# Start-up reordering: early PE matmuls, zeroing of the odd half of agg moved to Pool and Vector, and the first chunks' candidate work rearranged

A Trainium2 kernel in raw Bass, reviewed for correctness before it was run.

## The reference

~~~python
import numpy as np
import jax
import jax.numpy as jnp
def _softmax(x, axis=-1):
    return jax.nn.softmax(x, axis=axis)
def _gelu(x):
    return jax.nn.gelu(x, approximate=True)
def _silu(x):
    return jax.nn.silu(x)
def _sigmoid(x):
    return jax.nn.sigmoid(x)
def _layernorm(x, axis=-1, eps=1e-05):
    m = jnp.mean(x, axis=axis, keepdims=True)
    v = jnp.var(x, axis=axis, keepdims=True)
    return (x - m) / jnp.sqrt(v + eps)
def _scatter_add(tgt, idx, src, axis=0):
    return tgt.at[idx].add(src)
def _segment_sum(src, seg, n):
    return jax.ops.segment_sum(src, seg, n)
kernel_name = 'mk_gnn_preln_d1_gnn_r8_fca230'
def setup_inputs(seed: int=0):
    np.random.seed(seed)
    _w = jnp.asarray
    def _rec_inputs():
        import jax
        import jax.numpy as jnp
        _gk = jax.random.key(seed)
        x = -0.000202 + 1 * jax.random.normal(jax.random.fold_in(_gk, 1), (6250, 64), jnp.float32)
        _s = jax.random.randint(jax.random.fold_in(_gk, 2), (100000,), 0, 6250, jnp.int32)
        _d = jax.random.randint(jax.random.fold_in(_gk, 3), (100000,), 0, 6250, jnp.int32)
        _loop = jnp.arange(6250, dtype=jnp.int32)
        src = jnp.concatenate([_s, _d, _loop])
        dst = jnp.concatenate([_d, _s, _loop])
        _o = jnp.argsort(dst, stable=True)
        src = src[_o]
        dst = dst[_o]
        edge_attr_64 = -5.16925e-05 + 1.00005 * jax.random.normal(jax.random.fold_in(_gk, 11), (206250, 64), jnp.float32)
        return (x, src, dst, edge_attr_64)
    x, src, dst, edge_attr_64 = _rec_inputs()
    def _L0_gnn_setup():
        import jax, jax.numpy as jnp
        import numpy as np
        N_NODES = 12500
        N_EDGES = 200000
        D = 64
        key = jax.random.key(seed)
        ks = jax.random.split(key, 7)
        x = jax.random.normal(ks[0], (N_NODES, D), dtype=jnp.float32)
        edge_index = jax.random.randint(ks[1], (2, N_EDGES), 0, N_NODES, dtype=jnp.int64)
        edge_attr = jax.random.normal(ks[2], (N_EDGES, D), dtype=jnp.float32)
        s = 1.0 / np.sqrt(D)
        W1 = jax.random.normal(ks[3], (D, D), dtype=jnp.float32) * s
        b1 = jnp.zeros((D,), dtype=jnp.float32)
        W2 = jax.random.normal(ks[4], (D, D), dtype=jnp.float32) * s
        b2 = jnp.zeros((D,), dtype=jnp.float32)
        return {'x': x, 'edge_index': edge_index, 'edge_attr': edge_attr, 'W1': W1, 'b1': b1, 'W2': W2, 'b2': b2}
    _L0_gnn_all = _L0_gnn_setup()
    _L0_gnn_in = {k: v for k, v in _L0_gnn_all.items() if k in ('W1', 'b1', 'W2', 'b2')}
    del _L0_gnn_all
    return {'x': x, 'src': src, 'dst': dst, 'edge_attr_64': edge_attr_64, 'L0_gnn_W1': _L0_gnn_in['W1'], 'L0_gnn_b1': _L0_gnn_in['b1'], 'L0_gnn_W2': _L0_gnn_in['W2'], 'L0_gnn_b2': _L0_gnn_in['b2']}
def reference(x, src, dst, edge_attr_64, L0_gnn_W1, L0_gnn_b1, L0_gnn_W2, L0_gnn_b2):
    import jax
    import jax.numpy as jnp
    def _L0_gnn_ref(x, edge_index, edge_attr, W1, b1, W2, b2):
        import jax, jax.numpy as jnp
        import numpy as np
        N_NODES = 12500
        N_EDGES = 200000
        D = 64
        src = edge_index[0]
        dst = edge_index[1]
        msg = jax.nn.relu(x[src] + edge_attr)
        agg = jax.ops.segment_sum(msg, dst, num_segments=x.shape[0])
        h = x + agg
        h = jax.nn.relu(h @ W1 + b1)
        return h @ W2 + b2
    edge_index = jnp.stack([src, dst])
    h = jnp.maximum(_layernorm(x, axis=-1), 0.0)
    x = x + _L0_gnn_ref(h, edge_index, edge_attr_64, L0_gnn_W1, L0_gnn_b1, L0_gnn_W2, L0_gnn_b2)
    return x
_drawn_inputs = setup_inputs
def setup_inputs(seed=0):
    import zlib
    import numpy as np
    out = dict(_drawn_inputs(seed))
    spreads = {'L0_gnn_b1': (0.0, 0.8), 'L0_gnn_b2': (0.0, 0.8)}
    factors = {}
    for name, (base, spread) in spreads.items():
        noise = np.random.default_rng([zlib.crc32(name.encode()), seed]).standard_normal(out[name].shape)
        drawn = base * np.exp(spread * noise) if base else spread * noise
        out[name] = jnp.asarray(drawn.astype(out[name].dtype))
    for name, factor in factors.items():
        out[name] = (out[name] * factor).astype(out[name].dtype)
    return out
~~~

## The kernel before

This version passed the check below.

Parts that the change does not touch are left out, as marked.

~~~python
from contextlib import ExitStack
import numpy as np
import concourse.bass as bass
from concourse import mybir
from concourse.alu_op_type import AluOpType as ALU
ACT = mybir.ActivationFunctionType
F32 = mybir.dt.float32
I32 = mybir.dt.int32
U8 = mybir.dt.uint8
AX_X = mybir.AxisListType.X
P = 128
D = 64
EPS = 1e-5
ROW_BYTES = 4 * D
N_NODES = 6250
N_EDGES = 206250
NODES_PER_PART = -(-N_NODES // P)
NODES_PAD = NODES_PER_PART * P
GROUP = 7
N_GROUPS = NODES_PER_PART // GROUP
assert N_GROUPS * GROUP == NODES_PER_PART
TILES_PER_CHUNK = 13
CHUNK = TILES_PER_CHUNK * P
N_CHUNKS = -(-N_EDGES // CHUNK)
EDGES_PAD = N_CHUNKS * CHUNK
SLOTS = 4
PAIR = 2
PAIRS = SLOTS // PAIR
TURNS = N_CHUNKS // SLOTS
assert TURNS * SLOTS == N_CHUNKS
MARGIN = 8
WIN = 64
AGG_COLS = MARGIN + NODES_PAD + WIN
BLOCK = 64
ENDS = 2
SEGMENT_STEPS = 3
N_BLOCKS = NODES_PAD // BLOCK
BANK = 512
TURN_ROWS = (4, GROUP - 4)
TURNS_BESIDE = ((0, 1), (2, 3), (4, 5), (6,))
FIRST_HALF = 4
NEAR_CHUNKS, FAR_CHUNKS = slice(0, 3 * SLOTS), slice(3 * SLOTS, N_CHUNKS)
PART = 192
FIRST_PART_TURN = 2
LOOP_PARTS = TURNS - FIRST_PART_TURN
LOOP_NODES = LOOP_PARTS * PART
LAST_NODES = 6048
END_PARTS = ((LOOP_NODES, LAST_NODES), (LAST_NODES, NODES_PAD))
END_COLS = NODES_PAD - LOOP_NODES
PENULT, LAST = LOOP_PARTS, LOOP_PARTS + 1
N_PARTS = LOOP_PARTS + len(END_PARTS)
PARTS = [(k * PART, (k + 1) * PART) for k in range(LOOP_PARTS)] + list(END_PARTS)
LAST_CHUNK = -(-LAST_NODES * N_EDGES // (N_NODES * CHUNK)) + 1
assert LOOP_NODES < LAST_NODES and N_CHUNKS - SLOTS < LAST_CHUNK < N_CHUNKS
WEIGHT_LOADS = 9
PE_MAX = 4
END_LATE = 3
END_EARLY = TILES_PER_CHUNK - END_LATE
CHUNKS_FREE = 2
CANDS_FREE = CHUNKS_FREE * PE_MAX
CAND = GROUP
ROWS_AT = (28, 16)
ROWS_A_LOAD = 16
ROW_TILES = (TURNS - 1) * PAIRS * sum(ROWS_AT) // P
def row_chunk(k):
    half = -(-P * (k + 1) // sum(ROWS_AT)) - 1
    return half // PAIRS + 1, half % PAIRS * PAIR + (k + 1) % PAIR
ROW_CHUNKS = [row_chunk(k) for k in range(ROW_TILES)]
PE_SPARED = ROW_CHUNKS[2::5]
assert (TURNS - 1, SLOTS - 1) not in ROW_CHUNKS and len(set(ROW_CHUNKS)) == ROW_TILES
assert len(PE_SPARED) % PE_MAX == 0
KEY_BLOCKS = N_GROUPS
KEYS_BEHIND = 1
POOL_LOW = 3
NEAR_GROUPS = sum(len(g) for g in TURNS_BESIDE[:3])
PAIRED = -(-GROUP // 2)
CAND_BANKS = 4
F16 = mybir.dt.float16
BF16 = mybir.dt.bfloat16
SCALE = 2048.0
assert D ** 0.5 * SCALE < 65504
ROUND = 1.5 * 2.0 ** 23
def pe_tiles(t, u):
    return PE_MAX - int((t, u) in PE_SPARED) if (t, u) != (0, 0) else 0
def row_tiles(t, u):
    return int((t, u) in ROW_CHUNKS)
def pool_tiles(t, u):
    return TILES_PER_CHUNK - pe_tiles(t, u) - row_tiles(t, u)
def pe_before(t, u, i=0):
    return sum(pe_tiles(c // SLOTS, c % SLOTS) for c in range(t * SLOTS + u)) + i
def pool_through(t, u):
    return sum(pool_tiles(k, u) for k in range(t + 1))
def rows_through(t, u):
    return P * (sum(k <= t for k, slot in ROW_CHUNKS if slot == u))
def row_before(k):
    t, u = ROW_CHUNKS[k]
    before = [turn for turn, slot in ROW_CHUNKS[:k] if slot == u]
    return before[-1] * SLOTS + u if before else None
def cand_bank(t, u, i):
    return pe_before(t, u, i) % CAND_BANKS
def bank_uses_before(t, u, i):
    before = pe_before(t, u, i)
    return before - CAND_BANKS + 1 if before >= CAND_BANKS else None
def row_share(t, h, edges):
    begin = ((t - 1) * PAIRS + h) * sum(ROWS_AT) + (ROWS_AT[0] if edges else 0)
# ... lines 106 to 108 left out
def build(nc, x_nodes, x_cols, x_t, src_t, src_rows, src_keys, src_cands, dst_t, base_t, edges_t, w1, b1, w2, b2, out):
    h_table = nc.dram_tensor("h_table", [NODES_PAD, D], F32, kind="Internal").ap()
    h_bytes = h_table.rearrange("n d -> (n d)").bitcast(U8)
    h_store = h_table.rearrange("(a p b) d -> p a (b d)", a=N_GROUPS, p=P)
    key_table = nc.dram_tensor("key_table", [P, P * PE_MAX], F16, kind="Internal").ap()
    with ExitStack() as ctx:
        def sb(name, shape, dt=F32):
            return ctx.enter_context(nc.sbuf_tensor(name, shape, dt))
        def sem(name):
            return ctx.enter_context(nc.semaphore(name))
        x_c = sb("x_c", [2 * D, N_GROUPS * PAIRED * P])
        h_a = sb("h_a", [P, NODES_PER_PART, D])
        centring = sb("centring", [2 * D, 2 * D])
        edge_sum = x_c[:, 0:TILES_PER_CHUNK * D].rearrange("p (r d) -> p r d", d=D)
        x_sq = sb("x_sq", [P, NODES_PER_PART, D])
        part_x = sb("part_x", [2 * D, PART // 2])
        part_z1 = sb("part_z1", [2 * D, PART // 2])
        part_out = sb("part_out", [2 * D, PART // 2])
        end_x = sb("end_x", [2 * D, END_COLS // 2])
        end_z1 = sb("end_z1", [2 * D, END_COLS // 2])
        end_out = sb("end_out", [2 * D, END_COLS // 2])
        near_sum = sb("near_sum", [P, TILES_PER_CHUNK])
        near_mean = sb("near_mean", [P, TILES_PER_CHUNK])
        near_ssq = sb("near_ssq", [P, TILES_PER_CHUNK])
        near_std = sb("near_std", [P, TILES_PER_CHUNK])
# ... lines 134 to 210 left out
        ps_edge = ctx.enter_context(nc.psum_tensor("ps_edge", [P, 2 * BANK], F32))
        ps = [ctx.enter_context(nc.psum_tensor(f"ps{i}", [P, BANK], F32)) for i in range(2)] + \
            [ps_edge[:, i * BANK:(i + 1) * BANK] for i in range(2)]
        edge_near = ps_edge[:, 0:TILES_PER_CHUNK * D].rearrange("p (r d) -> p r d", d=D)
        ps_cand = [ctx.enter_context(nc.psum_tensor(f"ps_cand{i}", [P, BANK], F32)) for i in range(CAND_BANKS)]
        wide_bank = ps_cand[:CAND_BANKS - 1] + ps
        group_bank = [bank[:, 0:GROUP * D].rearrange("p (b d) -> p b d", d=D) for bank in wide_bank]
        keys_bank = ps_cand[CAND_BANKS - 1]
        x_loaded = [sem(f"x_loaded{g}") for g in range(N_GROUPS)]
        meta_loaded = sem("meta_loaded")
        keys_loaded = sem("keys_loaded")
        near_centred = sem("near_centred")
        near_squared = sem("near_squared")
        near_summed = sem("near_summed")
        near_std_ready = sem("near_std_ready")
        centring_made = sem("centring_made")
        part_loaded = sem("part_loaded")
        second_begun = sem("second_begun")
        store_begun = sem("store_begun")
        part_ends_made = sem("part_ends_made")
        weights_loaded = sem("weights_loaded")
        consts_made = sem("consts_made")
        iota_made = sem("iota_made")
        odd_half_zeroed = sem("odd_half_zeroed")
        ident_made = sem("ident_made")
        dve_step = sem("dve_step")
        centred = sem("centred")
        squared = sem("squared")
        summed_sq = sem("summed_sq")
# ... lines 240 to 246 left out
        flag_ready = sem("flag_ready")
        keys_made = sem("keys_made")
        keys_stored = sem("keys_stored")
        row_picked = sem("row_picked")
# ... lines 251 to 300 left out
        def slot_rows(t, u):
            shift = 1 - row_tiles(t, u)
            return gath_wide[u][:, shift:shift + TILES_PER_CHUNK, :]
        def gather_rows(rows, idx, tiles, signal, released=None):
            for r in range(tiles):
                if released is not None and r in released:
                    nc.gpsimd.wait_ge(cands_ready, released[r])
                nc.gpsimd.indirect_dma_start(
                    out=rows[:, r, :], out_offset=None, in_=h_table,
# ... lines 310 to 368 left out
        def _(sp):
            sp.dma_start(x_c[:, x_piece(1)], x_cols[:, x_piece(1)]).then_inc(x_loaded[1], 16)
            sp.dma_start(idx_all[:, 0:SLOTS, :], src_t[:, 0:SLOTS, :]).then_inc(first_idx_loaded, 16)
            for g in range(3, N_GROUPS, 2):
                sp.dma_start(x_c[:, x_piece(g)], x_cols[:, x_piece(g)]).then_inc(x_loaded[g], 16)
            sp.dma_start(src_k[:, :], src_keys).then_inc(keys_loaded, 16)
            for h in range(PAIRS):
                sp.dma_start(edge_pair[h][:, :, :, :], edges_t[:, h * PAIR:(h + 1) * PAIR, :, :]
                             ).then_inc(edge_loaded[h], 16)
            for g in range(N_GROUPS):
                sp.wait_ge(h_ready, g + 1)
                sp.dma_start(h_store[:, g, :], h_a[:, group_rows(g), :].rearrange("p b d -> p (b d)")
                             ).then_inc(h_stored, 16)
            sp.wait_ge(keys_made, 1)
            sp.dma_start(key_table, key_h[:, :]).then_inc(keys_stored, 16)
            sp.wait_ge(keys_stored, 16)
            for h in range(1, PAIRS):
# ... lines 386 to 417 left out
            sp.dma_start(idx_all[:, SLOTS:, :], src_t[:, SLOTS:, :]).then_inc(late_idx_loaded, 16)
            sp.dma_start(row_idx[:, :], src_rows).then_inc(row_idx_loaded, 16)
            for half in range(2):
                rows = slice(half * D, (half + 1) * D)
# ... lines 422 to 425 left out
            sp.dma_start(end_x[:, :], x_t[:, LOOP_NODES // 2:]).then_inc(weights_loaded, 16)
            sp.wait_ge(row_at_made, 1)
            sp.wait_ge(h_stored, 16 * N_GROUPS)
            for t in range(1, FIRST_PART_TURN + 1):
# ... lines 430 to 468 left out
                sp.wait_ge(again_stored, 16 * N_PARTS)
            sp.wait_ge(out_stored, 16 * N_PARTS)
        @block.gpsimd
        def _(pool):
            nc.gpsimd.iota(iota_i[:, :], [[1, P]], base=0, channel_multiplier=0).then_inc(iota_made, 1)
            nc.gpsimd.iota(iota_p[:, :], [[0, 1]], base=0, channel_multiplier=1).then_inc(iota_made, 1)
            nc.gpsimd.iota(key_iota_i[:, :], [[P, KEY_BLOCKS]], base=0, channel_multiplier=1).then_inc(iota_made, 1)
            part_ends = part_ends_i[:, :].rearrange("p (t u) -> p t u", u=SLOTS)
            nc.gpsimd.iota(part_ends[:, :, 0:1], [[PART, TURNS], [0, 1]], base=-PART, channel_multiplier=0
                           ).then_inc(part_ends_made, 1)
            nc.gpsimd.iota(part_ends[:, :, 1:SLOTS], [[PART, TURNS], [0, SLOTS - 1]], base=0, channel_multiplier=0
                           ).then_inc(part_ends_made, 1)
            def gather_first():
                for r in range(TILES_PER_CHUNK):
                    nc.gpsimd.indirect_dma_start(
                        out=slot_rows(0, 0)[:, r, :], out_offset=None, in_=x_nodes,
                        in_offset=bass.IndirectOffsetOnAxis(ap=idx_all[:, 0, r:r + 1], axis=0),
                    ).then_inc(gathered[0], 16)
            def gather_chunk(t, u):
                if (t, u) == (1, 0):
                    pool.wait_ge(late_idx_loaded, 16)
                pool.wait_ge(summed, t * SLOTS + (u + 1))
                n, m, k = pool_tiles(t, u), pe_tiles(t, u), row_tiles(t, u)
                released = {i * n // m: pe_before(t, u, i) + 1 for i in range(m)}
                if not alone(t, u):
# ... lines 494 to 518 left out
        def _(act):
# ... lines 520 to 530 left out
            def deviation(groups):
                j = slice(groups[0] * GROUP, (groups[-1] + 1) * GROUP)
                act.wait_ge(summed_sq, groups[-1] + 1)
                nc.scalar.activation(row_std[:, j], row_ssq[:, j], ACT.Sqrt, bias=eps_col[:, 0:1],
                                     scale=1.0 / D).then_inc(std_ready, 1)
            for g in range(FIRST_HALF + 1):
                square(g)
            deviation(range(FIRST_HALF))
            for g in range(FIRST_HALF + 1, N_GROUPS):
                square(g)
            deviation(range(FIRST_HALF, N_GROUPS))
            def spread_keys():
                act.wait_ge(keys_spread, 1)
                nc.scalar.activation(key[1], keys_bank[:, 0:P * PE_MAX], ACT.Copy).then_inc(key_loaded[0], 16)
            for g in range(N_GROUPS):
                act.wait_ge(h_ready, g + 1)
                nc.scalar.activation(table_hi[:, g, :, :], h_a[:, group_rows(g), :].rearrange("p b d -> p d b"),
                                     ACT.Copy, scale=SCALE).then_inc(table_hi_made, 1)
                if g == KEYS_BEHIND:
                    spread_keys()
            def zero_odd_half():
                act.wait_ge(ident_made, 1)
                nc.scalar.activation(agg[D:2 * D, :], iota_f[D:2 * D, 0:1].to_broadcast([D, AGG_COLS]), ACT.Copy,
                                     scale=0.0).then_inc(odd_half_zeroed, 1)
            agg_rows = agg[0:D, MARGIN:MARGIN + NODES_PAD].rearrange("d (a p b) -> d a b p", a=N_GROUPS, b=GROUP)
            def copy_turned(g):
                for k, n in enumerate(TURN_ROWS):
                    b = sum(TURN_ROWS[:k])
                    act.wait_ge(turned, g * len(TURN_ROWS) + k + 1)
                    nc.scalar.activation(agg_rows[:, g, b:b + n, :],
                                         ps[turn_bank(g, k)][0:D, 0:n * P].rearrange("d (b p) -> d b p", p=P),
                                         ACT.Copy).then_inc(turned_copied, 1)
            def copy_edges(t, u):
                if u % PAIR == 0 or first(t):
                    act.wait_ge(edge_loaded[u // PAIR], t * 16 + 16)
                nc.scalar.activation(edge_near, edge[u], ACT.Copy).then_inc(edge_copied, 1)
            def key_differences(t, u):
                n = pe_tiles(t, u) * P
                if u % PAIR == 0 or first(t):
                    act.wait_ge(key_loaded[u // PAIR], t * 16 + 16)
# ... lines 571 to 575 left out
                last.then_inc(key_distances, 1)
            def key_hots(t, u):
                n = pe_tiles(t, u) * P
                act.wait_ge(key_distances, t * SLOTS + u - 1)
                nc.scalar.activation(keyhot[u % 2][:, :, 0:n], keyhot[u % 2][:, :, 0:n], ACT.Relu,
                                     bias=hot_bias[:, 0:1], scale=-1.0 / SCALE).then_inc(act_hots, 1)
            def compare_keys(t, u):
                key_differences(t, u)
                key_hots(t, u)
            def copy_next(t, u):
                act.wait_ge(parted, t * SLOTS + u)
                copy_edges(t, u)
            def near_square():
                act.wait_ge(near_centred, 1)
                nc.scalar.activation(msg, slot_rows(0, 0), ACT.Square).then_inc(near_squared, 1)
            def near_deviation():
                act.wait_ge(near_summed, 1)
                nc.scalar.activation(near_std[:, :], near_ssq[:, :], ACT.Sqrt, bias=eps_col[:, 0:1], scale=1.0 / D
                                     ).then_inc(near_std_ready, 1)
            act.sem_inc(act_hots, 2)
            act.wait_ge(key_bias_made, 1)
            for g in TURNS_BESIDE[0]:
                copy_turned(g)
            compare_keys(0, 2)
            near_square()
            near_deviation()
            for g in TURNS_BESIDE[1]:
                copy_turned(g)
            compare_keys(0, 3)
            for g in TURNS_BESIDE[2]:
                copy_turned(g)
            act.wait_ge(turned_copied, NEAR_GROUPS * len(TURN_ROWS))
            copy_edges(0, 1)
            compare_keys(1, 0)
            for g in TURNS_BESIDE[3]:
                copy_turned(g)
            copy_next(0, 2)
            zero_odd_half()
            for u in range(1, SLOTS):
                copy_next(*back(1, u, 2))
                compare_keys(1, u)
            act.wait_ge(weights_loaded, 16 * WEIGHT_LOADS)
            for t in range(FIRST_PART_TURN, TURNS):
                for u in range(SLOTS):
                    if u == SLOTS - 1:
                        act.wait_ge(layer1_done, t - (FIRST_PART_TURN - 1))
                        first_relu(part_z1[:, :], part_bank[0], z1_ready)
                    copy_next(*back(t, u, 2))
                    compare_keys(t, u)
            copy_next(TURNS - 1, SLOTS - 2)
            act.wait_ge(layer1_done, PENULT + 1)
# ... lines 627 to 638 left out
                    first_relu(part_z1[:, :], part_bank[0], again_z1)
                act.wait_ge(again_layer1, PENULT + 1)
                first_relu(end_z1[:, end_cols(PENULT)], end_bank(PENULT, 0), again_z1)
                act.wait_ge(again_layer1, LAST + 1)
                first_relu(end_z1[:, end_cols(LAST)], end_bank(LAST, 0), again_z1)
        @block.vector
        def _(dve):
            steps = [0]
            def then(ins):
                steps[0] += 1
                ins.then_inc(dve_step, 1)
                dve.wait_ge(dve_step, steps[0])
            nc.vector.memset(ones_col[:, :], 1.0)
            nc.vector.memset(hot_bias[:, :], 1.0 / SCALE)
            nc.vector.memset(eps_col[:, :], EPS).then_inc(consts_made, 1)
            dve.wait_ge(iota_made, 3)
            nc.vector.tensor_copy(key_iota[:, :], key_iota_i[:, :])
            nc.vector.tensor_scalar(key_bias[:, :], key_iota_i[:, :], -1.0, None, ALU.mult).then_inc(key_bias_made, 1)
            nc.vector.tensor_copy(iota_pf[:, :], iota_p[:, :])
            then(nc.vector.tensor_copy(iota_f[:, :], iota_i[:, :]))
            nc.vector.tensor_scalar(ident[:, :], iota_f[:, :], iota_pf[:, 0:1], None,
                                    ALU.is_equal).then_inc(ident_made, 1)
            dve.wait_ge(ident_made, 1)
            for half in (slice(0, D), slice(D, 2 * D)):
                nc.vector.memset(centring[half, D - half.start:2 * D - half.start], 0.0).then_inc(centring_made, 1)
                nc.vector.tensor_scalar(centring[half, half], ident[half, half], -1.0 / D, None, ALU.add
                                        ).then_inc(centring_made, 1)
            nc.vector.tensor_scalar(row_pick[:, 1, :], iota_pf[:, 0:1].to_broadcast([P, P]), 1.0, None, ALU.is_equal
                                    ).then_inc(row_picked, 1)
            def quotient(out, steps_of, n):
                then(nc.vector.tensor_scalar(steps_of[0], n, 1.0 / CAND, -(CAND // 2) / CAND, ALU.mult, ALU.add))
                then(nc.vector.tensor_scalar(steps_of[1], steps_of[0], ROUND, None, ALU.add))
                return nc.vector.tensor_scalar(out, steps_of[1], -ROUND, None, ALU.add)
            def compare_first_keys():
                dve.wait_ge(key_loaded[0], 16)
                for a in range(KEY_BLOCKS):
                    last = nc.vector.tensor_scalar(keyhot[1][:, a, :], key[1], key_iota[:, a:a + 1], 1.0 / SCALE,
                                                   ALU.is_equal, ALU.mult)
                last.then_inc(keyhot_ready, 1)
            def square_sums(g):
                dve.wait_ge(squared, g + 1)
                nc.vector.tensor_reduce(row_ssq[:, group_rows(g)], x_sq[:, group_rows(g), :], AX_X,
                                        ALU.add).then_inc(summed_sq, 1)
            def inverse(half, groups):
                j = slice(groups[0] * GROUP, (groups[-1] + 1) * GROUP)
                dve.wait_ge(std_ready, half + 1)
                then(nc.vector.reciprocal(row_rstd[:, j], row_std[:, j]))
            def scaled(g):
                nc.vector.scalar_tensor_tensor(
                    out=h_a[:, group_rows(g), :], in0=group_bank[g], scalar=0.0,
                    in1=row_rstd[:, group_rows(g)].unsqueeze(2).to_broadcast([P, GROUP, D]),
                    op0=ALU.max, op1=ALU.mult).then_inc(h_ready, 1)
            for g in range(FIRST_HALF + 1):
                square_sums(g)
            dve.wait_ge(keys_loaded, 16)
            quotient(key_h[:, :], quot_k, src_k[:, :]).then_inc(keys_made, 1)
            inverse(0, range(FIRST_HALF))
            for g in range(FIRST_HALF + 1, N_GROUPS):
                scaled(g - FIRST_HALF - 1)
                square_sums(g)
            for g in range(N_GROUPS - FIRST_HALF - 1, FIRST_HALF):
                scaled(g)
            inverse(1, range(FIRST_HALF, N_GROUPS))
            for g in range(FIRST_HALF, N_GROUPS):
                scaled(g)
            for g in range(N_GROUPS):
                if g == 1:
                    compare_first_keys()
                dve.wait_ge(table_hi_made, g + 1)
                nc.vector.scalar_tensor_tensor(out=table_lo[:, g, :, :],
                                               in0=h_a[:, group_rows(g), :].rearrange("p b d -> p d b"), scalar=SCALE,
                                               in1=table_hi[:, g, :, :], op0=ALU.mult, op1=ALU.subtract
                                               ).then_inc(table_made, 1)
            def candidate_masks(t):
                n = SLOTS * PE_MAX
                return nc.vector.tensor_tensor(cand_mask[:, bass.ds(t * n, n), :],
                                               cand[:, bass.ds(t * SLOTS, SLOTS), :].rearrange("p c r -> p (c r)").unsqueeze(2)
                                               .to_broadcast([P, n, CAND]),
                                               iota_f[:, 0:CAND].unsqueeze(1).to_broadcast([P, n, CAND]),
                                               ALU.is_equal).then_inc(masks_made, 1)
            def candidate_numbers():
# ... lines 720 to 739 left out
            def outside_edges():
# ... lines 741 to 755 left out
                nc.vector.scalar_tensor_tensor(out=outside[:, :], in0=last_base[:, :],
                                               scalar=float(LAST_NODES + MARGIN), in1=outside_1[:, :],
                                               op0=ALU.is_lt, op1=ALU.max).then_inc(outside_ready, 1)
            def begin_picks(t, u):
                if pe_before(t, u):
                    dve.wait_ge(selected, pe_before(t, u))
                if u == 0:
                    dve.wait_ge(masks_made, t + 1)
            def mask_candidates(t, u, i):
                c = t * SLOTS + u
                mask = cand_mask[:, bass.ds(c * PE_MAX + (PE_MAX - pe_tiles(t, u) + i), 1), :]
                dve.wait_ge(cands_ready, pe_before(t, u, i) + (1 + CANDS_FREE))
                nc.vector.tensor_tensor(picked[i][:, :, :],
                                        ps_cand[cand_bank(t, u, i)][:, 0:D * CAND].rearrange("p (d b) -> p d b", b=CAND),
                                        mask.to_broadcast([P, D, CAND]), ALU.mult).then_inc(masked, 1)
            def add_candidates(t, u, i):
                column = i if alone(t, u) else TILES_PER_CHUNK - pe_tiles(t, u) + i
                dve.wait_ge(masked, pe_before(t, u, i) + 1)
                nc.vector.tensor_reduce(slot_rows(t, u)[:, column, :], picked[i][:, :, :], AX_X, ALU.add).then_inc(selected, 1)
            def window_onehot(t, u):
                c = t * SLOTS + u
                if u % 2 and not first(t):
                    dve.wait_ge(scattered, c - SLOTS + 1)
                nc.vector.tensor_tensor(onehot[u][:, :, :], iota_f[:, 0:WIN].unsqueeze(1).to_broadcast([P, ENDS, WIN]),
                                        place[:, bass.ds(c, 1), :].rearrange("p c k -> p (c k)").unsqueeze(2)
                                        .to_broadcast([P, ENDS, WIN]),
                                        ALU.is_equal)
            def combine(t, u, between=None, ready=None):
                begin_picks(t, u)
                for i in range(pe_tiles(t, u)):
# ... lines 786 to 816 left out
            def add_parts(t, u):
                dve.wait_ge(parted, t * SLOTS + u + 1)
                nc.vector.tensor_reduce(ends[u][:, :, :], parts[:, :, :, :], AX_X, ALU.add).then_inc(ends_ready, 1)
            def segment_step(step, t, u):
                if step == 0:
                    sum_edges(t, u)
# ... lines 823 to 850 left out
            def window_base(t, u):
                return dve.value_load(base_i[0:1, bass.ds(t * SLOTS + u, 1)], min_val=0, max_val=N_NODES - 1)
            def accumulate(t, u, base=None, scattered_through=0, behind=False):
                if base is None:
                    base = window_base(t, u)
# ... lines 856 to 859 left out
                nc.vector.tensor_tensor(agg[:, window], agg[:, window],
                                        scatter_window(t, u), ALU.add).then_inc(accumulated, 1)
            def chunk(t, u, since=2, between=None, late=(6, 5)):
                if u == 0:
                    candidate_masks(t)
                if u % 2:
                    for n in late:
                        accumulate(*back(t, u, n), scattered_through=n - late[-1], behind=True)
                if since >= 1:
                    combine(*back(t, u, 1), between, back(t, u, 2) if since >= 2 else None)
            def near_centre():
                dve.wait_ge(gathered[0], 16 * TILES_PER_CHUNK)
                then(nc.vector.tensor_reduce(near_sum[:, :], slot_rows(0, 0), AX_X, ALU.add))
                then(nc.vector.tensor_scalar(near_mean[:, :], near_sum[:, :], 1.0 / D, None, ALU.mult))
                nc.vector.tensor_tensor(slot_rows(0, 0), slot_rows(0, 0),
                                        near_mean[:, :].unsqueeze(2).to_broadcast([P, TILES_PER_CHUNK, D]),
                                        ALU.subtract).then_inc(near_centred, 1)
            def near_square_sums():
                dve.wait_ge(near_squared, 1)
                nc.vector.tensor_reduce(near_ssq[:, :], msg, AX_X, ALU.add).then_inc(near_summed, 1)
            def near_scaled():
                dve.wait_ge(near_std_ready, 1)
                then(nc.vector.reciprocal(near_rstd[:, :], near_std[:, :]))
                then(nc.vector.scalar_tensor_tensor(
                    out=slot_rows(0, 0), in0=slot_rows(0, 0), scalar=0.0,
                    in1=near_rstd[:, :].unsqueeze(2).to_broadcast([P, TILES_PER_CHUNK, D]), op0=ALU.max, op1=ALU.mult))
            near_centre()
            dve.wait_ge(row_idx_loaded, 16)
            nc.vector.tensor_scalar(row_at[:, :], row_idx[:, :], float(ROW_BYTES), None, ALU.mult).then_inc(row_at_made, 1)
            dve.wait_ge(meta_loaded, 16 * 3)
            candidate_numbers()
            candidate_masks(0)
            near_square_sums()
            for k in range(ENDS):
                sides(NEAR_CHUNKS, k)
            window_places(NEAR_CHUNKS)
            near_scaled()
            combine(0, 0)
            chunk(0, 2, late=())
            chunk(0, 3, late=())
            chunk(1, 0)
            dve.wait_ge(odd_half_zeroed, 1)
            nc.vector.memset(agg[0:D, 0:MARGIN], 0.0)
            dve.wait_ge(turned_copied, N_GROUPS * len(TURN_ROWS))
            nc.vector.memset(agg[0:D, MARGIN + NODES_PAD:], 0.0).then_inc(accumulated, 1)
            for u in range(SLOTS):
                if u > 0:
                    chunk(1, u, late=(5,) if u == 1 else (6, 5))
                if u < ENDS:
                    sides(FAR_CHUNKS, u)
                if u == ENDS:
                    window_places(FAR_CHUNKS)
            covered_edges()
            least_covered()
# ... lines 914 to 917 left out
            for t in range(FIRST_PART_TURN, TURNS):
                for u in range(SLOTS):
                    chunk(t, u, between=t if u == SLOTS - 1 else None)
            t, u = TURNS - 1, SLOTS - 1
            accumulate(t - 1, u, base_before, 1)
# ... lines 923 to 941 left out
            dve.wait_ge(outside_counted, 1)
            nc.vector.tensor_copy(outside_i[0:1, 0:1], ps_cand[3][0:1, BANK - 1:BANK]).then_inc(flag_ready, 1)
            accumulate(TURNS - 1, 3, bases[3])
            dve.wait_ge(accumulated, 1 + N_CHUNKS)
# ... lines 946 to 951 left out
            with dve.If(flag > 0):
                dve.wait_ge(out_stored, 16 * N_PARTS)
                nc.vector.tensor_scalar(offset[:, :, :], place[:, :, :], 0.0, None, ALU.is_ge).then_inc(g_step, 1)
                dve.wait_ge(g_step, 1)
                nc.vector.scalar_tensor_tensor(out=offset[:, :, :], in0=place[:, :, :], scalar=float(WIN),
                                               in1=offset[:, :, :], op0=ALU.is_lt, op1=ALU.mult).then_inc(g_step, 1)
                dve.wait_ge(g_step, 2)
                for k, seen in enumerate((stray, stray_lo)):
                    nc.vector.tensor_tensor(seen[:, :, :], side[:, :, k, :], offset[:, :, k].unsqueeze(2)
                                            .to_broadcast([P, N_CHUNKS, TILES_PER_CHUNK]), ALU.mult).then_inc(g_step, 1)
                dve.wait_ge(g_step, 4)
                nc.vector.tensor_tensor(stray_lo[:, :, :], stray[:, :, :], stray_lo[:, :, :], ALU.max).then_inc(g_step, 1)
                dve.wait_ge(g_step, 5)
                nc.vector.scalar_tensor_tensor(out=stray_lo[:, :, :], in0=dst_i[:, :, :], scalar=1.0,
                                               in1=stray_lo[:, :, :], op0=ALU.add, op1=ALU.mult).then_inc(g_step, 1)
                dve.wait_ge(g_step, 6)
                nc.vector.tensor_tensor(stray[:, :, :], dst_i[:, :, :], stray_lo[:, :, :], ALU.subtract).then_inc(g_step, 1)
                dve.wait_ge(g_step, 7)
                nc.vector.memset(stray_lo[:, 0, 0:1], 0.0).then_inc(g_free, 1)
                with dve.Fori(0, N_CHUNKS) as c:
# ... lines 972 to 979 left out
                    with dve.Fori(0, N_BLOCKS) as b:
# ... lines 981 to 989 left out
                        block = bass.ds(b * BLOCK + MARGIN, BLOCK)
                        nc.vector.tensor_tensor(agg[:, block], agg[:, block], ps[0][:, 0:BLOCK], ALU.add).then_inc(g_accumulated, 1)
                        dve.wait_ge(g_accumulated, done + 1)
                with dve.Fori(0, LOOP_PARTS) as k:
                    nc.vector.tensor_copy(again_nodes, agg[:, bass.ds(k * PART + MARGIN, PART)]).then_inc(again_copied, 1)
                    dve.wait_ge(again_layer2, k + 1)
                    dve.wait_ge(again_loaded, k * 16 + 16)
# ... lines 997 to 1002 left out
        def _(pe):
# ... lines 1004 to 1032 left out
            def candidates(t, u):
                c = t * SLOTS + u
                pe.wait_ge(act_hots, c + 1)
                for i in range(pe_tiles(t, u)):
# ... lines 1037 to 1040 left out
                    for a in range(KEY_BLOCKS):
                        for half in (table_hi, table_lo):
                            last = nc.tensor.matmul(bank[:, 0:D * CAND], keyhot[u % 2][:, a, i * P:(i + 1) * P],
                                                    half[:, a, :, :].rearrange("p d b -> p (d b)"),
                                                    start=(a == 0 and half is table_hi),
                                                    stop=(a == KEY_BLOCKS - 1 and half is table_lo))
                    last.then_inc(cands_ready, 1)
            def scatter_rows(c, cols, done):
# ... lines 1049 to 1051 left out
                for r in range(cols.start, cols.stop):
                    for k in range(ENDS):
                        last = nc.tensor.matmul(bank[k * D:(k + 1) * D, :], rows_of[:, k, r, :], onehot[u][:, k, :],
                                                start=(r == 0), stop=(r == TILES_PER_CHUNK - 1))
                if cols.stop == TILES_PER_CHUNK:
                    last.then_inc(scattered, 1)
            def scatter_chunk(t, u):
                c = t * SLOTS + u
                if u % PAIR:
                    pe.wait_ge(accumulated, c + 1)
                pe.wait_ge(ends_ready, c + 1)
                scatter_ends(u, scatter_window(t, u), scattered)
            pe.wait_ge(centring_made, 4)
            for g in range(N_GROUPS):
                centre_group(g)
            pe.wait_ge(row_picked, 1)
            pe.wait_ge(keys_made, 1)
            nc.tensor.matmul(keys_bank[:, 0:P * PE_MAX], row_pick[:, 1, :], key_h[:, :], start=True, stop=True
                             ).then_inc(keys_spread, 1)
            for g in TURNS_BESIDE[0]:
                turn_h(g)
            first_candidates()
            for g in TURNS_BESIDE[1]:
                turn_h(g)
            for u in range(2, SLOTS):
# ... lines 1077 to 1113 left out
            nc.tensor.matmul(ps_cand[3][0:1, BANK - 1:BANK], outside[:, :], ones_col[:, :], start=True,
                             stop=True).then_inc(outside_counted, 1)
            pe.wait_ge(out_ready, LOOP_PARTS)
            scatter_rows(N_CHUNKS - 1, slice(0, END_EARLY), N_CHUNKS)
# ... lines 1118 to 1144 left out
def kernel(x, src, dst, edge_attr_64, L0_gnn_W1, L0_gnn_b1, L0_gnn_W2, L0_gnn_b2):
# ... lines 1146 to 1181 left out
    args = [nc.dram_tensor(name, a.shape, mybir.dt.from_np(a.dtype), kind="ExternalInput").ap()
            for name, a in arrays.items()]
    args.append(nc.dram_tensor("out", [2 * D, NODES_PAD // 2], F32, kind="ExternalOutput").ap())
# ... lines 1185 to 1190 left out
~~~

## The change

The change shortens the start of the kernel. Eight matmuls on a zeroed fp16 tile keep TensorE busy while the first loads arrive, and the zeroing of `agg[D:2*D, :]` moves off ScalarE, split at column 3000 between GpSimd and VectorE. The key quotients move up to after the third square sum, and ScalarE squares the near rows before it finishes the hots of chunk (0, 2). VectorE takes the first candidate mask while it waits for the near deviation, with the first two `combine` calls written out by hand for this.

~~~diff
--- before.py
+++ after.py
@@ -73,8 +73,11 @@
 KEYS_BEHIND = 1
 POOL_LOW = 3
 NEAR_GROUPS = sum(len(g) for g in TURNS_BESIDE[:3])
 PAIRED = -(-GROUP // 2)
+WAKES = 8
+KEYS_AFTER = 3
+DVE_ZEROS = 3000
 CAND_BANKS = 4
 F16 = mybir.dt.float16
 BF16 = mybir.dt.bfloat16
 SCALE = 2048.0
@@ -117,8 +120,9 @@
         def sem(name):
             return ctx.enter_context(nc.semaphore(name))
         x_c = sb("x_c", [2 * D, N_GROUPS * PAIRED * P])
         h_a = sb("h_a", [P, NODES_PER_PART, D])
+        wake = sb("wake", [P, BANK], F16)
         centring = sb("centring", [2 * D, 2 * D])
         edge_sum = x_c[:, 0:TILES_PER_CHUNK * D].rearrange("p (r d) -> p r d", d=D)
         x_sq = sb("x_sq", [P, NODES_PER_PART, D])
         part_x = sb("part_x", [2 * D, PART // 2])
@@ -223,8 +227,9 @@
         near_squared = sem("near_squared")
         near_summed = sem("near_summed")
         near_std_ready = sem("near_std_ready")
         centring_made = sem("centring_made")
+        wake_made = sem("wake_made")
         part_loaded = sem("part_loaded")
         second_begun = sem("second_begun")
         store_begun = sem("store_begun")
         part_ends_made = sem("part_ends_made")
@@ -477,8 +482,9 @@
             nc.gpsimd.iota(part_ends[:, :, 0:1], [[PART, TURNS], [0, 1]], base=-PART, channel_multiplier=0
                            ).then_inc(part_ends_made, 1)
             nc.gpsimd.iota(part_ends[:, :, 1:SLOTS], [[PART, TURNS], [0, SLOTS - 1]], base=0, channel_multiplier=0
                            ).then_inc(part_ends_made, 1)
+            nc.gpsimd.memset(agg[D:2 * D, DVE_ZEROS:], 0.0).then_inc(odd_half_zeroed, 1)
             def gather_first():
                 for r in range(TILES_PER_CHUNK):
                     nc.gpsimd.indirect_dma_start(
                         out=slot_rows(0, 0)[:, r, :], out_offset=None, in_=x_nodes,
@@ -547,12 +553,8 @@
                 nc.scalar.activation(table_hi[:, g, :, :], h_a[:, group_rows(g), :].rearrange("p b d -> p d b"),
                                      ACT.Copy, scale=SCALE).then_inc(table_hi_made, 1)
                 if g == KEYS_BEHIND:
                     spread_keys()
-            def zero_odd_half():
-                act.wait_ge(ident_made, 1)
-                nc.scalar.activation(agg[D:2 * D, :], iota_f[D:2 * D, 0:1].to_broadcast([D, AGG_COLS]), ACT.Copy,
-                                     scale=0.0).then_inc(odd_half_zeroed, 1)
             agg_rows = agg[0:D, MARGIN:MARGIN + NODES_PAD].rearrange("d (a p b) -> d a b p", a=N_GROUPS, b=GROUP)
             def copy_turned(g):
                 for k, n in enumerate(TURN_ROWS):
                     b = sum(TURN_ROWS[:k])
@@ -595,10 +597,11 @@
             act.sem_inc(act_hots, 2)
             act.wait_ge(key_bias_made, 1)
             for g in TURNS_BESIDE[0]:
                 copy_turned(g)
-            compare_keys(0, 2)
+            key_differences(0, 2)
             near_square()
+            key_hots(0, 2)
             near_deviation()
             for g in TURNS_BESIDE[1]:
                 copy_turned(g)
             compare_keys(0, 3)
@@ -609,9 +612,8 @@
             compare_keys(1, 0)
             for g in TURNS_BESIDE[3]:
                 copy_turned(g)
             copy_next(0, 2)
-            zero_odd_half()
             for u in range(1, SLOTS):
                 copy_next(*back(1, u, 2))
                 compare_keys(1, u)
             act.wait_ge(weights_loaded, 16 * WEIGHT_LOADS)
@@ -647,8 +649,9 @@
             def then(ins):
                 steps[0] += 1
                 ins.then_inc(dve_step, 1)
                 dve.wait_ge(dve_step, steps[0])
+            nc.vector.memset(wake[:, :], 0.0).then_inc(wake_made, 1)
             nc.vector.memset(ones_col[:, :], 1.0)
             nc.vector.memset(hot_bias[:, :], 1.0 / SCALE)
             nc.vector.memset(eps_col[:, :], EPS).then_inc(consts_made, 1)
             dve.wait_ge(iota_made, 3)
@@ -664,8 +667,9 @@
                 nc.vector.tensor_scalar(centring[half, half], ident[half, half], -1.0 / D, None, ALU.add
                                         ).then_inc(centring_made, 1)
             nc.vector.tensor_scalar(row_pick[:, 1, :], iota_pf[:, 0:1].to_broadcast([P, P]), 1.0, None, ALU.is_equal
                                     ).then_inc(row_picked, 1)
+            nc.vector.memset(agg[D:2 * D, 0:DVE_ZEROS], 0.0).then_inc(odd_half_zeroed, 1)
             def quotient(out, steps_of, n):
                 then(nc.vector.tensor_scalar(steps_of[0], n, 1.0 / CAND, -(CAND // 2) / CAND, ALU.mult, ALU.add))
                 then(nc.vector.tensor_scalar(steps_of[1], steps_of[0], ROUND, None, ALU.add))
                 return nc.vector.tensor_scalar(out, steps_of[1], -ROUND, None, ALU.add)
@@ -688,11 +692,12 @@
                     out=h_a[:, group_rows(g), :], in0=group_bank[g], scalar=0.0,
                     in1=row_rstd[:, group_rows(g)].unsqueeze(2).to_broadcast([P, GROUP, D]),
                     op0=ALU.max, op1=ALU.mult).then_inc(h_ready, 1)
             for g in range(FIRST_HALF + 1):
+                if g == KEYS_AFTER:
+                    dve.wait_ge(keys_loaded, 16)
+                    quotient(key_h[:, :], quot_k, src_k[:, :]).then_inc(keys_made, 1)
                 square_sums(g)
-            dve.wait_ge(keys_loaded, 16)
-            quotient(key_h[:, :], quot_k, src_k[:, :]).then_inc(keys_made, 1)
             inverse(0, range(FIRST_HALF))
             for g in range(FIRST_HALF + 1, N_GROUPS):
                 scaled(g - FIRST_HALF - 1)
                 square_sums(g)
@@ -883,23 +888,30 @@
                 then(nc.vector.scalar_tensor_tensor(
                     out=slot_rows(0, 0), in0=slot_rows(0, 0), scalar=0.0,
                     in1=near_rstd[:, :].unsqueeze(2).to_broadcast([P, TILES_PER_CHUNK, D]), op0=ALU.max, op1=ALU.mult))
             near_centre()
-            dve.wait_ge(row_idx_loaded, 16)
-            nc.vector.tensor_scalar(row_at[:, :], row_idx[:, :], float(ROW_BYTES), None, ALU.mult).then_inc(row_at_made, 1)
             dve.wait_ge(meta_loaded, 16 * 3)
             candidate_numbers()
             candidate_masks(0)
             near_square_sums()
+            dve.wait_ge(row_idx_loaded, 16)
+            nc.vector.tensor_scalar(row_at[:, :], row_idx[:, :], float(ROW_BYTES), None, ALU.mult).then_inc(row_at_made, 1)
             for k in range(ENDS):
                 sides(NEAR_CHUNKS, k)
             window_places(NEAR_CHUNKS)
+            begin_picks(0, 1)
+            mask_candidates(0, 1, 0)
             near_scaled()
-            combine(0, 0)
-            chunk(0, 2, late=())
+            window_onehot(0, 0)
+            for i in range(pe_tiles(0, 1)):
+                if i > 0:
+                    mask_candidates(0, 1, i)
+                segment_step(i, 0, 0)
+                add_candidates(0, 1, i)
+            window_onehot(0, 1)
             chunk(0, 3, late=())
             chunk(1, 0)
-            dve.wait_ge(odd_half_zeroed, 1)
+            dve.wait_ge(odd_half_zeroed, 2)
             nc.vector.memset(agg[0:D, 0:MARGIN], 0.0)
             dve.wait_ge(turned_copied, N_GROUPS * len(TURN_ROWS))
             nc.vector.memset(agg[0:D, MARGIN + NODES_PAD:], 0.0).then_inc(accumulated, 1)
             for u in range(SLOTS):
@@ -1060,8 +1072,11 @@
                 if u % PAIR:
                     pe.wait_ge(accumulated, c + 1)
                 pe.wait_ge(ends_ready, c + 1)
                 scatter_ends(u, scatter_window(t, u), scattered)
+            pe.wait_ge(wake_made, 1)
+            for _ in range(WAKES):
+                nc.tensor.matmul(keys_bank[:, :], wake[:, 0:P], wake[:, :], start=True, stop=True)
             pe.wait_ge(centring_made, 4)
             for g in range(N_GROUPS):
                 centre_group(g)
             pe.wait_ge(row_picked, 1)
~~~

## The check

The check is the build for the chip, then a run in the instruction-level simulator with its race detector on. The run must end, and the outputs must be finite and agree with the reference within bounds. The ways it can end:

A. it passes
B. a data race: two accesses to the same memory (SBUF, PSUM or DRAM) that nothing orders, a PSUM bank conflict among them
C. a semaphore race: a wait that different increments can meet, or an increment or clear that is not ordered with a wait and can change what the wait sees
D. deadlock or hang: instructions wait on each other for ever, whether the build finds the cycle, the simulator stops, or the run times out
E. NaN or inf turns up in an output or on the way
F. wrong values: finite, but they differ from the reference by more than the check allows
G. a read of memory that was never written or still holds another tile's data, or an access out of bounds
H. the build refuses the kernel: no space, an operand or instruction that the hardware rules do not allow, or a check of the builder such as low-precision accumulation
I. the chip stops the program with an error

## The review, before the run

**Candidate masks, the least trusted place.** `candidate_masks(0)` writes `cand_mask` on VectorE and `mask_candidates(0, 1, 0)` reads it on the same engine.
- The kernel treats same-engine read-after-write as needing a wait, as `dve.wait_ge(masked, ...)` shows. The Trainium skill's VectorE page agrees that the drain alone does not make it safe.
- Previously `combine(0, 0)` called `begin_picks(0, 0)`, which waits `masks_made >= 1`. Now only `begin_picks(0, 1)` runs. With u = 1 and `pe_before(0, 1) = 0`, it waits for nothing.
- `near_scaled()`, whose `then` would cover the masks, now comes after the first mask read. The waits on `near_squared`, `row_idx_loaded` and `cands_ready` depend only on work older than the masks.
- The order therefore rests on a VectorE wait inside `sides` or `window_places`, whose bodies are left out. A later VectorE instruction's semaphore covers earlier ones; `consts_made` is used that way.
- Most partitions hold 13 edges of a single node, so the two ends must be kept from counting twice. That seems to need dependent steps, hence a `then`. This is likely but not shown.

**Inlined combine.** Row chunks start at turn 2, so (0, 1) is not spared and `pe_tiles(0, 1) = 4`.
- The masks are i = 0 early and then 1..3. `masked` reaches i + 1 before each add, and `selected` ends at 4 as before.
- `picked[i]` is distinct for each i.
- `segment_step(3, 0, 0)` is called although `SEGMENT_STEPS = 3`. It is harmless if the function falls through for 3, which the hidden `combine` may also rely on.
- `window_onehot(0, 0)` still follows `near_scaled`, whose `then` orders both `place` and the near rows.

**Deadlock.** The early mask waits `cands_ready >= 9`, which is the first tile after the eight free counts.
- PE's `first_candidates` appears to need only `keyhot_ready`, the tables and `turn_h(0..1)`, all upstream of `near_centre`.
- ScalarE now holds `key_hots(0, 2)` behind `near_centred`. VectorE reaches that after 13 * 16 gather counts and needs nothing from chunk (0, 2).
- `near_square` still follows `key_differences(0, 2)`, which needs `key_loaded[1]`. SP's visible order puts `sp.wait_ge(row_at_made, 1)` after the key work, so moving `row_at` later should close no cycle. The meta loads are hidden but are needed early.

**agg odd half.** Pool writes columns 3000..6343 of partitions 64..127 and VectorE writes 0..2999, so they are disjoint.
- ScalarE's `agg_rows` touches partitions 0..63.
- There are two increments in all, and the wait is `dve.wait_ge(odd_half_zeroed, 2)`, so no subset can satisfy it. It precedes the first `accumulated` increment, which gates the other users.
- An alias of `agg` in the hidden allocations would matter; none is visible.

**Wake matmuls.** `wake` is zeroed before `wake_made`, and PE waits for it.
- The output is `[128, 512]` fp32, exactly one bank. The operands are fp16 128x128 and 128x512.
- `keys_bank` is `ps_cand[3]`, which `wide_bank` excludes. Its next writer is the keys matmul on the same engine with `start=True`, over all 512 columns. ScalarE reads only after `keys_spread`. No engine shares the bank during the wakes.

**Keys moved earlier.** `keys_loaded` comes from an SP DMA with no earlier wait. `keys_made` still rises once, before PE and SP use it. `quot_k` scratch would matter if it aliased squares of groups 3 or 4.

**ScalarE reorder.** `near_square` writes `msg` before the key hots, which use `keyhot[0]`. `key_hots(0, 2)` still waits `key_distances >= 1`, and `act_hots` reaches 3 as before.

**Space and numerics.** `wake` adds 1 KiB per partition and one semaphore. `edge_sum` reusing `x_c` hints that space is watched, but 1 KiB probably fits. Arithmetic and summation order look unchanged.

Chances: A 74%, B 11%, C 3%, D 4%, E 1%, F 2%, G 1%, H 3%, I 1%.

Forecast: A.

## The result

The version failed with a data race.

~~~text
RaceCondition: Serialization hazard (Pool instruction with Q7 core 4 writing SBUF partitions 64-79 then Pool instruction with Q7 core 0 writing SBUF partitions 64-79): the earlier instruction is Pool instruction #10 and engine Pool is only synchronized with Pool instructions through #4 when the current instruction issues; two Q7 cores both reading, or both writing, the same 16 SBUF partitions at the same time can corrupt data and hang the Pool engine (seen on trn2 hardware). Make the Pool engine wait for the earlier instruction's completion before it issues the current one.
Earlier instruction:
I-8403 :  PL Iota out=[dt.int32@part_ends_i_set+1:[[124, 128], [4, 31], [1, 3]]] pattern=[[192, 31], [0, 3]] base=0 channel_multiplier=0  update:S[part_ends_made]++1
Current instruction:
I-8404 :  PL Memset out=[dt.float32@agg_set+409016:[[6344, 64], [1, 3344]]] mode=Const constant=0  update:S[odd_half_zeroed]++1
~~~

## The repair

A later version passed the same check. Against the failing version:

~~~diff
--- before.py
+++ after.py
@@ -477,18 +477,19 @@
         def _(pool):
             nc.gpsimd.iota(iota_i[:, :], [[1, P]], base=0, channel_multiplier=0).then_inc(iota_made, 1)
             nc.gpsimd.iota(iota_p[:, :], [[0, 1]], base=0, channel_multiplier=1).then_inc(iota_made, 1)
             nc.gpsimd.iota(key_iota_i[:, :], [[P, KEY_BLOCKS]], base=0, channel_multiplier=1).then_inc(iota_made, 1)
             part_ends = part_ends_i[:, :].rearrange("p (t u) -> p t u", u=SLOTS)
             nc.gpsimd.iota(part_ends[:, :, 0:1], [[PART, TURNS], [0, 1]], base=-PART, channel_multiplier=0
                            ).then_inc(part_ends_made, 1)
             nc.gpsimd.iota(part_ends[:, :, 1:SLOTS], [[PART, TURNS], [0, SLOTS - 1]], base=0, channel_multiplier=0
                            ).then_inc(part_ends_made, 1)
+            pool.wait_ge(part_ends_made, 2)
             nc.gpsimd.memset(agg[D:2 * D, DVE_ZEROS:], 0.0).then_inc(odd_half_zeroed, 1)
             def gather_first():
                 for r in range(TILES_PER_CHUNK):
                     nc.gpsimd.indirect_dma_start(
                         out=slot_rows(0, 0)[:, r, :], out_offset=None, in_=x_nodes,
                         in_offset=bass.IndirectOffsetOnAxis(ap=idx_all[:, 0, r:r + 1], axis=0),
                     ).then_inc(gathered[0], 16)
             def gather_chunk(t, u):
                 if (t, u) == (1, 0):
~~~

## Why

The fault is the new GpSimd memset, placed directly behind the iotas with no wait between:

`nc.gpsimd.iota(part_ends[:, :, 1:SLOTS], ...).then_inc(part_ends_made, 1)`
`nc.gpsimd.memset(agg[D:2 * D, DVE_ZEROS:], 0.0).then_inc(odd_half_zeroed, 1)`

The two write different bytes. The iota writes `part_ends_i`, rows of 124 (31 turns by 4 slots) on 128 partitions. The memset writes `agg` from element 409016. That is 64 * 6344 + 3000, so partition 64, column 3000, for 64 partitions and 6344 - 3000 = 3344 columns. No address overlaps, and the message claims none. It objects to two Q7 cores writing the same 16 partitions at once.

The iota starts at partition 0 and covers 128 partitions, so core 4 writes 64-79. The memset starts at partition 64, and the message puts core 0 on 64-79. In the checker's model, then, cores appear to be dealt out from an instruction's first partition. By that reading cores 1 to 3 take 80-127 in the memset, where cores 5 to 7 wrote in the iota.

The Trainium skill's GPSIMD engine reference says that consecutive Pool instructions are no barrier between cores, and that a core goes on to the next instruction once its own share is done. So core 0 can finish partitions 0-15 of the iota and begin the memset on 64-79 while core 4 is still writing its iota share there. The increment on `part_ends_made` orders nothing on Pool, because Pool does not wait on it here. Hence "only synchronized with Pool instructions through #4", while the iota is #10.

The iotas had followed each other without waits in the version before, which passed. Their visible outputs span all partitions (`iota_i[:, :]`, `part_ends[:, :, 0:1]` and so on), so each core follows itself on its own partitions. The old zeroing ran on ScalarE, so Pool had no instruction with another start partition at this point. Moving the zeroing to Pool at `D` = 64 made the hazard.

The repair adds one line before the memset: `pool.wait_ge(part_ends_made, 2)`. The two `part_ends` iotas each add 1, so the value 2 needs both complete. An instruction completes only when all eight cores have signalled, so no core is still writing the last iota when the memset issues. Each core reaches that iota only after its shares of the earlier ones. This cures the fault: it is a real completion wait, as the message asks, and it hides nothing from the checker.

That line is the only difference between the failing version and the passing one. The rest of the change is therefore not at fault in this check: the wake matmuls, the earlier key quotients, the ScalarE order, the hand-written `combine` with its early mask, and the VectorE half of the zeroing.

The evidence does not say which instruction #4 is. It does not say whether other pairs, such as the memset and an earlier iota, would have been reported too. The time the wait costs is not measured. A memset over all 128 partitions would avoid the change of cores, but it would need its own order against `agg[0:D]`; not run.

## On a chip

The checker's message says that two cores writing the same 16 partitions together can corrupt data and hang the Pool engine, and that this was seen on trn2 hardware, so the fault may do harm on a chip. The skill's GPSIMD reference supports the missing order between cores, but its stale-read case is a read of another core's write; harm from two writes to different tensors rests on the message alone. No run here was on a chip.

## The review in hindsight

The review missed the fault and forecast A. The gap shows at "Pool writes columns 3000..6343 of partitions 64..127 and VectorE writes 0..2999, so they are disjoint." That statement is true. But the memset was compared with the other users of `agg`, by bytes and by the `odd_half_zeroed` wait, and not with Pool's own earlier instructions. Whether Pool's own queue orders the memset behind the iotas, and whether different tensors make order needless, was left unasked.

The visible lines called for one more question. Five iotas on 128 partitions stand directly above a memset that starts at partition `D` = 64, with no `pool.wait_ge` between. The review asked whether same-engine order suffices for VectorE and `cand_mask`, and did not put the question to Pool, whose eight cores run apart.

That two writes to different bytes count as a hazard, and that core 0 takes partitions 64-79 here, is stated only by the message. The start partition and the absent wait were in the code.

The 11% on B appears to rest mainly on `cand_mask`, which the review called its least trusted place. The later version passed with those lines unchanged, so that suspicion was not the cause.

## What to carry to other kernels

When work moves to GpSimd, compare the start partition and partition count of the new instruction with those of the Pool instructions before and after it. A `then_inc` on the earlier instruction orders nothing on Pool until Pool waits for that completion, directly or through another engine's semaphore. Proving that the bytes are disjoint does not clear this hazard.
